# A change to a kernel

A Trainium2 kernel in raw Bass. Each change is traced through the code before it is run; then its result is given, and at the end why.

## The inputs

The reference program's inputs, by name, type and shape:

~~~text
x: float32 [50000, 256]
src: int32 [50000]
dst: int32 [50000]
edge_type_2: int32 [50000]
L0_gnn_W_rel: float32 [2, 256, 256]
L0_gnn_b_rel: float32 [2, 256]
L0_gnn_W_ih: float32 [1024, 256]
L0_gnn_b_ih: float32 [1024]
L0_gnn_b_hh: float32 [1024]
L0_gnn_W1: float32 [128, 256]
L0_gnn_b1: float32 [128]
L0_gnn_W2: float32 [128, 128]
L0_gnn_b2: float32 [128]
L0_gnn_W3: float32 [256, 128]
L0_gnn_b3: float32 [256]
~~~

## The kernel

This version passes the check below. Parts that the changes do not touch are left out, as marked.

~~~python
import concourse.bass as bass
from concourse import mybir
from contextlib import ExitStack
F32 = mybir.dt.float32
F16 = mybir.dt.float16
I32 = mybir.dt.int32
ALU = mybir.AluOpType
ACT = mybir.ActivationFunctionType
P = 128
D = 256
KH = D // P
NODES = 50000
EDGES = 50000
NUM_REL = 2
LN_EPS = 1e-5
BLOCKS = 4
ROWS = 125
COLS = EDGES // BLOCKS // ROWS
PAIR = 2 * P
BLOCK_PAIRS = (ROWS * COLS + 2 * (PAIR - 1)) // PAIR
BLOCK_TILES = 2 * BLOCK_PAIRS
BLOCK_SLOTS = BLOCK_PAIRS * PAIR
PAIRS = BLOCKS * BLOCK_PAIRS
TILES = 2 * PAIRS
PARTS = 3
SRC_LOW, DST_LOW = 5, 10
DST_HIGH = NODES.bit_length() - DST_LOW
assert max(NODES.bit_length() - SRC_LOW, SRC_LOW + DST_HIGH, DST_LOW) <= 11
BATCH = 10
BATCHES = COLS // BATCH
SPARE = 65536.0
FAR = 1.0e6
AGG_ROWS = -(-(NODES + PAIR) // P) * P
AGG_PART = AGG_ROWS // P * D
ZERO_REPS = 48
ZERO_W = AGG_PART // ZERO_REPS
assert ZERO_W * ZERO_REPS == AGG_PART
ZERO_DMAS = 6
UNIT = 512
UT = UNIT // P
UNITS = -(-NODES // UNIT)
CHUNKS = 6
WEIGHT_LOADS = 14
CHUNK_ROWS = [0, 512, 768, 128, 640, 896]
RH = D // 2
AGG_SCALE = 2.0 ** -6
class At:
    def __init__(self, j, u, unroll):
        self.j, self.u, self.unroll = j, u, unroll
    def __add__(self, off):
        return At(self.j, self.u + off, self.unroll)
    def __sub__(self, off):
        return At(self.j, self.u - off, self.unroll)
    @property
    def n(self):
        return self.j * self.unroll + self.u
    def slot(self, ring):
        assert self.unroll % ring == 0
        return self.u % ring
    def turn(self, ring):
        return self.j * (self.unroll // ring) + self.u // ring
    def within(self, count):
        return not isinstance(self.j, int) or 0 <= self.n < count
def wait_from(eng, sem, value):
    if not isinstance(value, int) or value > 0:
        eng.wait_ge(sem, value)
def run_steps(eng, first, loop_from, loop_to, last, unroll, step):
    for n in range(first, loop_from):
        step(At(0, n, unroll))
    with eng.Fori(loop_from // unroll, loop_to // unroll) as j:
        for u in range(unroll):
            step(At(j, u, unroll))
    for n in range(loop_to, last):
        step(At(0, n, unroll))
def build(nc, x, src, dst, rel, w_rel, b_rel, w_ih, b_ih, b_hh, w1, b1, w2, b2, w3, b3, out):
    ctx = ExitStack()
    with ctx:
        ctx.enter_context(nc.allow_non_contiguous_dma(reason="bias columns, once"))
        def sb(name, shape, dt=F32):
            return ctx.enter_context(nc.sbuf_tensor(name, shape, dt))
        def sem(name):
            return ctx.enter_context(nc.semaphore(name))
        bank = [ctx.enter_context(nc.psum_tensor(f"bank{i}", [P, 512], F32)) for i in range(8)]
        agg = nc.dram_tensor("agg", (AGG_ROWS, D), F32).ap()
        dst_rows = nc.dram_tensor("dst_rows", (TILES, P), F32).ap()
# ... lines 86 to 97 left out
        REL_W = KH * 2 * D
# ... lines 99 to 108 left out
        b1_col = sb("b1_col", [P, 1])
        b2_col = sb("b2_col", [P, 1])
# ... lines 111 to 129 left out
        before = sb("before", [P, 4, 2])
# ... lines 131 to 134 left out
        def tmp(name, shape, dt=F32):
            return prep_ctx.enter_context(nc.sbuf_tensor(name, shape, dt))
        upper = tmp("upper", [P, P])
        zeros = tmp("zeros", [P, ZERO_W])
# ... lines 139 to 150 left out
        parts_i = tmp("parts_i", [ROWS, PARTS, BLOCKS * COLS], I32)
        mixed_i = tmp("mixed_i", [ROWS, 2, BLOCKS * COLS], I32)
        dst_1 = tmp("dst_1", [ROWS, BLOCKS * COLS], I32)
        parts16 = tmp("parts16", [ROWS, PARTS, BLOCKS * COLS], F16)
        iota16 = tmp("iota16", [ROWS, P, BATCH], F16)
        hot_lane = tmp("hot_lane", [ROWS, 2, P, BATCH], F16)
        hot_is = tmp("hot_is", [ROWS, 2, BLOCK_TILES, BATCH], F16)
        hot_tile = tmp("hot_tile", [ROWS, 2, PARTS, BLOCK_TILES, BATCH], F16)
# ... lines 159 to 185 left out
        x1 = sb("x1", [P, UNIT])
        x1_hi = sb("x1_hi", [P, UNIT], F16)
        x1_lo = sb("x1_lo", [P, UNIT], F16)
        x2 = sb("x2", [P, UNIT])
        x2_hi = sb("x2_hi", [P, UNIT], F16)
        x2_lo = sb("x2_lo", [P, UNIT], F16)
        y = sb("y", [P, 2, UT, D])
        edges_in = sem("edges_in")
        weights_in = sem("weights_in")
        consts = sem("consts")
        zero_tile = sem("zero_tile")
        agg_zeroed = sem("agg_zeroed")
# ... lines 198 to 201 left out
        hot_is_ready = sem("hot_is_ready")
        iota_ready = sem("iota_ready")
        hot_ready = sem("hot_ready")
        hot_last_ready = sem("hot_last_ready")
        hot_used = sem("hot_used")
# ... lines 207 to 245 left out
        sum_done = sem("sum_done")
        summed_ready = sem("summed_ready")
        agg_loaded = [sem(f"agg_loaded{i}") for i in range(2)]
        x_added = [sem(f"x_added{i}") for i in range(2)]
        stored = [sem(f"stored{i}") for i in range(2)]
        row_hi_ready = sem("row_hi_ready")
        row_ready = sem("row_ready")
        row_hi_cleared = sem("row_hi_cleared")
# ... lines 254 to 263 left out
        x1_done = sem("x1_done")
        x1_f_ready = sem("x1_f_ready")
        x1_hi_ready = sem("x1_hi_ready")
        x1_ready = sem("x1_ready")
        x2_done = sem("x2_done")
        x2_f_ready = sem("x2_f_ready")
# ... lines 270 to 290 left out
        GROUPS = weight_groups()
        W_BANK = [bank[4 + g % 4] for g in range(len(GROUPS))]
        def part_view(b, lo, hi, k):
            v = b[:, lo:hi]
            return v.rearrange("p (k o) -> p k o", k=k) if k > 1 else v
        B_T, B_H, B_M, B_G = (bank[0:2], bank[2:4], bank[4:6], bank[6:8])
        N_C, N_X, N_Y = (bank[2:5], bank[5], bank[6:8])
        EDGE_RUN = dict(loop_from=8, loop_to=PAIRS - 8, unroll=4)
        NODE_RUN = dict(loop_from=4, loop_to=UNITS - 4, unroll=2)
        def unit_rows(u):
            return min(u * UNIT, NODES - UNIT) if isinstance(u, int) else u * UNIT
        def unit_view(t, u):
            return t[bass.ds(unit_rows(u), UNIT), :].rearrange("(p t) d -> p t d", t=UT)
        block = ctx.enter_context(nc.Block())
        @block.sync
        def _(sp):
            for i, t in enumerate((src, dst, rel)):
                sp.dma_start(edge_i[:, i, :, :], t.rearrange("(b p c) -> p b c", b=BLOCKS, c=COLS)).then_inc(edges_in, 16)
            for r in range(NUM_REL):
                sp.dma_start(rel_nat[:, r, :, :], w_rel[r, :, :].rearrange("(c p) i -> p c i", p=P)).then_inc(weights_in, 16)
            for c in range(CHUNKS // KH):
                row = CHUNK_ROWS[c]
                sp.dma_start(ih_nat[:, c::CHUNKS // KH, :],
                             w_ih[row:row + D, :].rearrange("(h p) i -> p h i", p=P)).then_inc(weights_in, 16)
            sp.dma_start(w1_nat[:, :], w1).then_inc(weights_in, 16)
            sp.dma_start(w2_nat[:, :], w2).then_inc(weights_in, 16)
            sp.dma_start(w3_nat[:, :, :], w3.rearrange("(c p) i -> p c i", p=P)).then_inc(weights_in, 16)
            sp.wait_ge(src_slots_ready, 1)
            def step(at):
                k = at + 6
                if k.within(PAIRS):
                    wait_from(sp, gathered[k.slot(4)], k.turn(4) * 32)
                    sp.dma_start(src_ring[:, k.slot(4), :],
                                 src_slot[:, bass.ds(k.n * 2, 2)]).then_inc(src_loaded[k.slot(4)], 16)
                k = at
                if isinstance(k.n, int) and k.n == 0:
                    sp.wait_ge(dst_row_ready, 1)
                    sp.dma_start(dst_rows.rearrange("(b t) p -> t b p", b=BLOCKS),
                                 dst_row_sb[:, :, :]).then_inc(dst_rows_stored, 16)
                    sp.wait_ge(dst_rows_stored, 16)
                if k.within(PAIRS):
                    wait_from(sp, same_ready, k.n - 3)
                    sp.dma_start(dst_ring[:, k.slot(4), :],
                                 dst_rows[bass.ds(k.n * 2, 2), :].rearrange("t p -> (t p)").partition_broadcast(P)
                                 ).then_inc(dst_loaded[k.slot(4)], 16)
            run_steps(sp, -6, last=PAIRS, step=step, **EDGE_RUN)
            sp.wait_ge(scattered, 32 * PAIRS)
            def node_step(at):
                k = at + 1
                if k.within(UNITS):
                    sp.wait_ge(row_hi_ready, k.n + 1)
                    sp.sem_inc(row_hi_cleared, 1)
                    wait_from(sp, chunk_done, (k.n - 1) * CHUNKS)
                    sp.sem_inc(row_hi_cleared, 1)
                    sp.dma_start_transpose(a_hi[:, k.slot(2), :, :, :].rearrange("p t h n -> p (t h) n"),
                                           row_hi[:, k.slot(2), :, :].rearrange("p t d -> p (t d)")
                                           ).then_inc(a_hi_turned[k.slot(2)], 16)
                    sp.wait_ge(row_ready, k.n + 1)
                    sp.sem_inc(row_cleared, 1)
                    sp.dma_start_transpose(a_lo[:, k.slot(2), :, :, :].rearrange("p t h n -> p (t h) n"),
                                           row_lo[:, k.slot(2), :, :].rearrange("p t d -> p (t d)")
                                           ).then_inc(a_lo_turned[k.slot(2)], 16)
                k = at + 3
                if k.within(UNITS):
                    wait_from(sp, row_ready, k.n - 1)
                    sp.dma_start(agg_in[:, k.slot(2), :, :], unit_view(agg, k.n)).then_inc(agg_loaded[k.slot(2)], 16)
                k = at - 3
                if k.within(UNITS):
                    sp.wait_ge(x_added[k.slot(2)], 16 * (k.turn(2) + 1))
                    if isinstance(k.n, int) and k.n == UNITS - 1:
                        sp.wait_ge(stored[(k - 1).slot(2)], 16 * ((k - 1).turn(2) + 1))
                    sp.dma_start(unit_view(out, k.n), y[:, k.slot(2), :, :]).then_inc(stored[k.slot(2)], 16)
            run_steps(sp, -3, last=UNITS + 3, step=node_step, **NODE_RUN)
            for s in range(2):
                sp.wait_ge(stored[s], 16 * len(range(s, UNITS, 2)))
        @block.gpsimd
        def _(pool):
            nc.gpsimd.iota(iotaf[:, :], [[1, P]], base=0, channel_multiplier=0,
                           allow_small_or_imprecise_dtypes=True)
            nc.gpsimd.iota(part_id[:, :], [[1, 1]], base=0, channel_multiplier=1,
                           allow_small_or_imprecise_dtypes=True)
            nc.gpsimd.iota(spare_row[:, :], [[P, 2]], base=NODES, channel_multiplier=1,
                           allow_small_or_imprecise_dtypes=True)
            nc.gpsimd.iota(pair_start[:, :, :], [[0, BLOCKS], [PAIR, BLOCK_PAIRS]], base=0, channel_multiplier=0,
                           allow_small_or_imprecise_dtypes=True)
            nc.gpsimd.memset(ones[:, :], 1.0)
            nc.gpsimd.memset(ones16[:, :], 1.0)
            nc.gpsimd.memset(eps[:, :], LN_EPS).then_inc(consts, 1)
            def times_last_part(n, q):
                pool.wait_ge(hot_is_ready, n + 1)
                wait_from(pool, hot_used, n - 1)
                nc.gpsimd.tensor_tensor(hot_tile[:, q, PARTS - 1, :, :], hot_is[:, q, :, :],
                                        parts16[:, PARTS - 1, bass.ds(n * BATCH, BATCH)].unsqueeze(1).to_broadcast(
                                            [ROWS, BLOCK_TILES, BATCH]), ALU.mult).then_inc(hot_last_ready, 1)
            times_last_part(0, 0)
            times_last_part(1, 1)
            with pool.Fori(1, BLOCKS * BATCHES // 2) as g:
                for q in range(2):
                    times_last_part(g * 2 + q, q)
            def step(at):
                k = at - 4
                if k.within(PAIRS):
                    pool.wait_ge(idx_ready, k.n + 1)
                    pool.wait_ge(summed_ready, k.n + 1)
                    if isinstance(k.n, int) and k.n == 0:
                        pool.wait_ge(agg_zeroed, 16 * ZERO_DMAS)
                    wait_from(pool, scattered, k.n * 32)
                    pool.sem_inc(scatters_cleared, 1)
                    for t in range(2):
                        nc.gpsimd.indirect_dma_start(
                            out=agg[:, :],
                            out_offset=bass.IndirectOffsetOnAxis(ap=scatter_idx[:, k.slot(4), t:t + 1], axis=0),
                            in_=summed[:, k.slot(2), t, :], in_offset=None, compute_op=ALU.add).then_inc(scattered, 16)
                k = at + 4
                if k.within(PAIRS):
                    pool.wait_ge(src_loaded[k.slot(4)], 16 * (k.turn(4) + 1))
                    wait_from(pool, normed, k.n - 3)
                    pool.sem_inc(gathers_cleared, 1)
                    for t in range(2):
                        nc.gpsimd.indirect_dma_start(
                            out=xg[:, k.slot(4), t, :], out_offset=None, in_=x[:, :],
                            in_offset=bass.IndirectOffsetOnAxis(ap=src_ring[:, k.slot(4), t:t + 1], axis=0)
                        ).then_inc(gathered[k.slot(4)], 16)
            run_steps(pool, -4, last=PAIRS + 4, step=step, **EDGE_RUN)
            def node_step(at):
                k = at - 2
                if k.within(UNITS):
                    pool.wait_ge(y_ready, k.n + 1)
                    nc.gpsimd.dma_start(out=y[:, k.slot(2), :, :], in_=unit_view(x, k.n),
                                        accum_op=ALU.add).then_inc(x_added[k.slot(2)], 16)
            run_steps(pool, 2, last=UNITS + 2, step=node_step, **NODE_RUN)
        @block.scalar
        def _(act):
            act.dma_start(brel_row[:, :], b_rel.rearrange("r d -> (r d)").partition_broadcast(2)).then_inc(weights_in, 16)
            act.dma_start(bih_col[:, :], b_ih.rearrange("(c p) -> p c", p=P)).then_inc(weights_in, 16)
            act.dma_start(bhh_col[:, :], b_hh.rearrange("(c p) -> p c", p=P)).then_inc(weights_in, 16)
            act.dma_start(b1_col[:, :], b1.rearrange("(p c) -> p c", c=1)).then_inc(weights_in, 16)
            act.dma_start(b2_col[:, :], b2.rearrange("(p c) -> p c", c=1)).then_inc(weights_in, 16)
            act.dma_start(b3_all[:, :], b3.partition_broadcast(P)).then_inc(weights_in, 16)
            act.wait_ge(zero_tile, 1)
            act.wait_ge(edges_in, 48)
            act.wait_ge(weights_in, 16 * WEIGHT_LOADS)
            agg_z = agg.rearrange("(p r) d -> p (r d)", p=P).rearrange("p (n w) -> p n w", w=ZERO_W)
            per = ZERO_REPS // ZERO_DMAS
            for i in range(ZERO_DMAS):
                act.dma_start(agg_z[:, i * per:(i + 1) * per, :],
                              zeros[:, :].unsqueeze(1).to_broadcast([P, per, ZERO_W])).then_inc(agg_zeroed, 16)
            act.wait_ge(consts, 1)
            nc.scalar.copy(iota16[:, :, :], iotaf[0:ROWS, :].unsqueeze(2).to_broadcast([ROWS, P, BATCH])).then_inc(iota_ready, 1)
            for g, (_, targets) in enumerate(GROUPS):
                act.wait_ge(w_turned, g + 1)
                for lo, hi, to_hi, _, k in targets:
                    last = nc.scalar.copy(to_hi, part_view(W_BANK[g], lo, hi, k))
                last.then_inc(w_hi, 1)
            for b in range(BLOCKS):
                act.wait_ge(block_placed, b + 1)
                nc.scalar.copy(placed[:, :, b * BLOCK_TILES:(b + 1) * BLOCK_TILES],
                               bank[b][:, 0:PARTS * BLOCK_TILES].rearrange("p (n t) -> p n t", n=PARTS)).then_inc(block_out, 1)
            def step(at):
                k = at - 4
                if k.within(PAIRS):
                    act.wait_ge(sum_done, k.n + 1)
                    wait_from(act, scattered, (k.n - 1) * 32)
                    nc.scalar.copy(summed[:, k.slot(2), :, :].rearrange("p t d -> p (t d)"),
                                   B_G[k.slot(2)][:, :]).then_inc(summed_ready, 1)
                k = at
                if k.within(PAIRS):
                    act.wait_ge(s_turned, k.n + 1)
                    nc.scalar.activation(s_hi[:, k.slot(2), :], B_T[k.slot(2)][:, :], ACT.Relu).then_inc(s_hi_ready, 1)
                k = at - 3
                if k.within(PAIRS):
                    act.wait_ge(same_before_ready, k.n + 1)
                    nc.scalar.activation(count_tmp[:, k.slot(2), 0, :], same_before[:, k.slot(2), 0, :], ACT.Copy,
                                         accum_out=before[:, k.slot(4), 0:1])
                    nc.scalar.activation(count_tmp[:, k.slot(2), 1:3, :], same_before[:, k.slot(2), 1:3, :], ACT.Copy,
                                         accum_out=before[:, k.slot(4), 1:2]).then_inc(before_ready, 1)
                k = at + 2
                if k.within(PAIRS):
                    act.wait_ge(var_ready, k.n + 1)
                    nc.scalar.activation(std[:, k.slot(2), :], mean_var[:, k.slot(4), :, 1], ACT.Sqrt,
                                         bias=eps[:, 0:1]).then_inc(std_ready, 1)
                k = at - 1
                if k.within(PAIRS):
                    act.wait_ge(h_done, k.n + 1)
                    nc.scalar.activation(h_hi[:, k.slot(2), :], B_H[k.slot(2)][:, :], ACT.Relu).then_inc(h_hi_ready, 1)
                k = at + 1
                if k.within(PAIRS):
                    act.wait_ge(shift_ready, k.n + 1)
                    for t in range(2):
                        last = nc.scalar.activation(xn[:, k.slot(2), t, :], xg[:, k.slot(4), t, :], ACT.Identity,
                                                    bias=shift[:, k.slot(2), t:t + 1], scale=rstd[:, k.slot(2), t:t + 1])
                    last.then_inc(normed, 1)
                k = at - 2
                if k.within(PAIRS):
                    act.wait_ge(m_done, k.n + 1)
                    nc.scalar.activation(m_hi[:, k.slot(2), :], B_M[k.slot(2)][:, :], ACT.Relu).then_inc(m_hi_ready, 1)
            run_steps(act, -2, last=PAIRS + 4, step=step, **EDGE_RUN)
            def gate(k, c):
                half = c // 3
                to, fn = ((g_i, ACT.Sigmoid), (g_g, ACT.Tanh), (g_o, ACT.Sigmoid))[c % 3]
                act.wait_ge(chunk_done, k.n * CHUNKS + c + 1)
                col = CHUNK_ROWS[c] // P
                nc.scalar.activation(to[:, half, :], N_C[c % 3][:, :], fn,
                                     bias=gate_b[:, col:col + 1], scale=1.0 / AGG_SCALE).then_inc(gate_ready, 1)
            def tanh_cell(k, half):
                act.wait_ge(cell_ready, k.n * KH + half + 1)
                nc.scalar.activation(tcell[:, half, :], cell[:, half, :], ACT.Tanh).then_inc(tcell_ready, 1)
            def node_step(at):
                k = at + 1
                if k.within(UNITS):
                    act.wait_ge(agg_loaded[k.slot(2)], 16 * (k.turn(2) + 1))
                    wait_from(act, a_hi_turned[k.slot(2)], 16 * k.turn(2))
                    nc.scalar.mul(row_hi[:, k.slot(2), :, :], agg_in[:, k.slot(2), :, :], AGG_SCALE).then_inc(row_hi_ready, 1)
                if at.within(UNITS):
                    for c in range(3):
                        gate(at, c)
                    tanh_cell(at, 0)
                k = at - 1
                if k.within(UNITS):
                    act.wait_ge(x1_done, k.n + 1)
                    nc.scalar.activation(x1[:, :], N_X[:, :], ACT.Relu, bias=b1_col[:, 0:1]).then_inc(x1_f_ready, 1)
                if at.within(UNITS):
                    gate(at, 3)
                if at.within(UNITS):
                    gate(at, 4)
                k = at - 1
                if k.within(UNITS):
                    act.wait_ge(x2_done, k.n + 1)
                    nc.scalar.activation(x2[:, :], N_X[:, :], ACT.Relu, bias=b2_col[:, 0:1]).then_inc(x2_f_ready, 1)
                if at.within(UNITS):
                    gate(at, 5)
                    tanh_cell(at, 1)
            run_steps(act, -1, last=UNITS + 1, step=node_step, **NODE_RUN)
        @block.vector
        def _(dve):
            done = [0]
            def chained(ins):
                done[0] += 1
                ins.then_inc(prep, 1)
                dve.wait_ge(prep, done[0])
            nc.vector.memset(zeros[:, :], 0.0).then_inc(zero_tile, 1)
            dve.wait_ge(consts, 1)
            nc.vector.tensor_scalar(ident[:, :], iotaf[:, :], part_id[:, 0:1], None, ALU.is_equal)
# ... lines 534 to 576 left out
            chained(nc.vector.tensor_scalar(tile_i[:, :, :], slot_i[:, :, :], 7, None, ALU.arith_shift_right))
            chained(nc.vector.tensor_copy(tile16[:, :], tile_i[:, :, :].rearrange("p b c -> p (b c)")))
            chained(nc.vector.tensor_scalar(tile_i[:, :, :], slot_i[:, :, :], P - 1, None, ALU.bitwise_and))
            nc.vector.tensor_copy(parts16[:, :, :], parts_i[:, :, :])
            chained(nc.vector.tensor_copy(lane16[:, :], tile_i[:, :, :].rearrange("p b c -> p (b c)")))
            for g, (_, targets) in enumerate(GROUPS):
                dve.wait_ge(w_hi, g + 1)
                for lo, hi, to_hi, to_lo, k in targets:
                    last = nc.vector.tensor_tensor(to_lo, part_view(W_BANK[g], lo, hi, k), to_hi, ALU.subtract)
                last.then_inc(w_lo, 1)
            dve.wait_ge(weights_in, 16 * WEIGHT_LOADS)
            nc.vector.tensor_tensor(gate_b[:, :], bih_col[:, :], bhh_col[:, :], ALU.add)
            chained(nc.vector.tensor_copy(brel_hi[:, :], brel_row[:, :]))
            chained(nc.vector.tensor_tensor(brel_parts[0:2, :], brel_row[:, :], brel_hi[:, :], ALU.subtract))
            nc.vector.tensor_copy(brel_parts[0:1, :], brel_hi[0:1, :]).then_inc(bias_ready, 1)
            def over(ap, width):
                return ap.unsqueeze(1).to_broadcast([ROWS, width, BATCH])
            def is_tile(n, q):
                wait_from(dve, hot_ready, n - 1)
                wait_from(dve, hot_last_ready, n - 1)
                nc.vector.tensor_tensor(hot_is[:, q, :, :], iota16[:, 0:BLOCK_TILES, :],
                                        over(tile16[:, bass.ds(n * BATCH, BATCH)], BLOCK_TILES),
                                        ALU.is_equal).then_inc(hot_is_ready, 1)
            def times_parts(n, q):
                dve.wait_ge(hot_is_ready, n + 1)
                wait_from(dve, hot_used, n - 1)
                for i in range(PARTS - 1):
                    nc.vector.tensor_tensor(hot_tile[:, q, i, :, :], hot_is[:, q, :, :],
                                            over(parts16[:, i, bass.ds(n * BATCH, BATCH)], BLOCK_TILES), ALU.mult)
                nc.vector.tensor_tensor(hot_lane[:, q, :, :], iota16[:, :, :],
                                        over(lane16[:, bass.ds(n * BATCH, BATCH)], P),
                                        ALU.is_equal).then_inc(hot_ready, 1)
# ... lines 609 to 705 left out
            run_steps(dve, -3, last=PAIRS + 3, step=step, **EDGE_RUN)
            def cell_of(k, half):
                dve.wait_ge(gate_ready, k.n * CHUNKS + half * 3 + 2)
                nc.vector.tensor_tensor(cell[:, half, :], g_i[:, half, :], g_g[:, half, :], ALU.mult).then_inc(cell_ready, 1)
            def hidden(k, half):
                dve.wait_ge(tcell_ready, k.n * KH + half + 1)
                nc.vector.tensor_tensor(hn[:, half, :], g_o[:, half, :], tcell[:, half, :], ALU.mult).then_inc(hn_f_ready, 1)
            def hidden_hi(k, half):
                dve.wait_ge(hn_f_ready, k.n * KH + half + 1)
                nc.vector.tensor_copy(hn_hi[:, k.slot(2), half, :], hn[:, half, :]).then_inc(hn_hi_ready, 1)
            def hidden_lo(k, half):
                dve.wait_ge(hn_hi_ready, k.n * KH + half + 1)
                nc.vector.tensor_tensor(hn_lo[:, k.slot(2), half, :], hn[:, half, :], hn_hi[:, k.slot(2), half, :],
                                        ALU.subtract).then_inc(hn_ready, 1)
            def result(k, part):
                rows = slice(part * UT // 2, (part + 1) * UT // 2)
                if part == 0:
                    dve.wait_ge(y_done, k.n + 1)
                    wait_from(dve, stored[k.slot(2)], 16 * k.turn(2))
                ins = nc.vector.tensor_tensor(y[:, k.slot(2), rows, :],
                                              N_Y[part][:, :].rearrange("p (t d) -> p t d", t=UT // 2),
                                              b3_all[:, :].unsqueeze(1).to_broadcast([P, UT // 2, D]), ALU.add)
                if part == 1:
                    ins.then_inc(y_ready, 1)
            def node_step(at):
                k = at + 1
                if k.within(UNITS):
                    dve.wait_ge(row_hi_ready, k.n + 1)
                    wait_from(dve, a_lo_turned[k.slot(2)], 16 * k.turn(2))
                    nc.vector.scalar_tensor_tensor(out=row_lo[:, k.slot(2), :, :], in0=agg_in[:, k.slot(2), :, :],
                                                   scalar=AGG_SCALE, in1=row_hi[:, k.slot(2), :, :],
                                                   op0=ALU.mult, op1=ALU.subtract).then_inc(row_ready, 1)
                if at.within(UNITS):
                    cell_of(at, 0)
                if (at - 2).within(UNITS):
                    result(at - 2, 0)
                if at.within(UNITS):
                    hidden(at, 0)
                if (at - 2).within(UNITS):
                    result(at - 2, 1)
                if at.within(UNITS):
                    hidden_hi(at, 0)
                k = at - 1
                if k.within(UNITS):
                    dve.wait_ge(x1_f_ready, k.n + 1)
                    nc.vector.tensor_copy(x1_hi[:, :], x1[:, :]).then_inc(x1_hi_ready, 1)
                if at.within(UNITS):
                    hidden_lo(at, 0)
                if k.within(UNITS):
                    dve.wait_ge(x1_hi_ready, k.n + 1)
                    nc.vector.tensor_tensor(x1_lo[:, :], x1[:, :], x1_hi[:, :], ALU.subtract).then_inc(x1_ready, 1)
                if at.within(UNITS):
                    cell_of(at, 1)
                k = at - 1
                if k.within(UNITS):
                    dve.wait_ge(x2_f_ready, k.n + 1)
                    nc.vector.tensor_copy(x2_hi[:, :], x2[:, :]).then_inc(x2_hi_ready, 1)
                    dve.wait_ge(x2_hi_ready, k.n + 1)
                    nc.vector.tensor_tensor(x2_lo[:, :], x2[:, :], x2_hi[:, :], ALU.subtract).then_inc(x2_ready, 1)
                if at.within(UNITS):
                    hidden(at, 1)
                    hidden_hi(at, 1)
                    hidden_lo(at, 1)
            run_steps(dve, -1, last=UNITS + 2, step=node_step, **NODE_RUN)
        @block.tensor
        def _(pe):
            pe.wait_ge(ident_ready, 1)
            pe.wait_ge(totals_ready, 1)
            nc.tensor.matmul(bank[0][:, 0:2 * BLOCKS], upper[0:ROWS, :], row_total[:, :], start=True, stop=True)
            nc.tensor.matmul(bank[0][:, 2 * BLOCKS:4 * BLOCKS], ones[0:ROWS, :], row_total[:, :],
                             start=True, stop=True).then_inc(prefix_ready, 1)
            pe.wait_ge(weights_in, 16 * WEIGHT_LOADS)
            for g, (blocks, _) in enumerate(GROUPS):
                wait_from(pe, w_lo, g - 3)
                for i, w in enumerate(blocks):
                    last = nc.tensor.transpose(W_BANK[g][:, i * P:(i + 1) * P], w, ident[:, :])
                last.then_inc(w_turned, 1)
            def place(n, b, q):
                pe.wait_ge(hot_ready, n + 1)
                pe.wait_ge(hot_last_ready, n + 1)
                for c in range(BATCH):
                    last = nc.tensor.matmul(bank[b][:, 0:PARTS * BLOCK_TILES], hot_lane[:, q, :, c],
                                            hot_tile[:, q, :, :, c].rearrange("p n t -> p (n t)"), start=False, stop=False)
                last.then_inc(hot_used, 1)
            def clear(b, start):
                return nc.tensor.matmul(bank[b][:, 0:PARTS * BLOCK_TILES], zeros[:, 0:P],
                                        zeros[:, 0:PARTS * BLOCK_TILES], start=start, stop=not start)
            pe.wait_ge(zero_tile, 1)
            pe.wait_ge(prefix_read, 1)
            for b in range(BLOCKS):
                clear(b, True)
                with pe.Fori(b * BATCHES // 2, (b + 1) * BATCHES // 2) as g:
                    for q in range(2):
                        place(g * 2 + q, b, q)
                clear(b, False).then_inc(block_placed, 1)
            pe.wait_ge(w_lo, len(GROUPS))
            pe.wait_ge(dst_slots_ready, 1)
            for b in range(BLOCKS):
# ... lines 804 to 809 left out
            def products(parts):
                (a_h, a_l), (b_h, b_l) = parts
                return (a_h, b_h), (a_l, b_h), (a_h, b_l)
            def step(at):
                older, newer = (at - 2).within(PAIRS), (at - 1).within(PAIRS)
                rel_of = {}
# ... lines 816 to 876 left out
            def chunk(k, c):
                wait_from(pe, gate_ready, k.n * CHUNKS + c - 2)
                if c == 0:
                    pe.wait_ge(a_hi_turned[k.slot(2)], 16 * (k.turn(2) + 1))
                    pe.wait_ge(a_lo_turned[k.slot(2)], 16 * (k.turn(2) + 1))
                todo = []
                for kk in range(KH):
                    w = [ihT[:, kk, s, c * P:(c + 1) * P] for s in range(2)]
                    v = [t[:, k.slot(2), :, kk, :] for t in (a_hi, a_lo)]
                    todo += products((w, v))
                for i, (lhs, rhs) in enumerate(todo):
                    last = nc.tensor.matmul(N_C[c % 3][:, :], lhs, rhs, start=i == 0, stop=i == len(todo) - 1)
                last.then_inc(chunk_done, 1)
            def mlp1(k):
                pe.wait_ge(hn_ready, (k.n + 1) * KH)
                wait_from(pe, x2_f_ready, k.n)
                todo = []
                for kk in range(KH):
                    w = [w1T[:, s, kk * RH:(kk + 1) * RH] for s in range(2)]
                    v = [t[:, k.slot(2), kk, :] for t in (hn_hi, hn_lo)]
                    todo += products((w, v))
                for i, (lhs, rhs) in enumerate(todo):
                    last = nc.tensor.matmul(N_X[:, :], lhs, rhs, start=i == 0, stop=i == len(todo) - 1)
                last.then_inc(x1_done, 1)
            def mlp2(k):
                pe.wait_ge(x1_ready, k.n + 1)
                todo = products(([w2T[:, s, :] for s in range(2)], (x1_hi[:, :], x1_lo[:, :])))
                for i, (lhs, rhs) in enumerate(todo):
                    last = nc.tensor.matmul(N_X[:, :], lhs, rhs, start=i == 0, stop=i == len(todo) - 1)
                last.then_inc(x2_done, 1)
            def mlp3(k):
                pe.wait_ge(x2_ready, k.n + 1)
                wait_from(pe, y_ready, k.n)
                for t in range(UT):
                    v = [u[:, t * P:(t + 1) * P] for u in (x2_hi, x2_lo)]
                    todo = products((v, [w3T[:, s, :] for s in range(2)]))
                    for i, (lhs, rhs) in enumerate(todo):
                        last = nc.tensor.matmul(N_Y[t // 2][:, (t % 2) * D:(t % 2 + 1) * D], lhs, rhs,
                                                start=i == 0, stop=i == len(todo) - 1)
                last.then_inc(y_done, 1)
            def node_step(at):
                now, last, older = at.within(UNITS), (at - 1).within(UNITS), (at - 2).within(UNITS)
                if now:
                    chunk(at, 0)
                    chunk(at, 1)
                if older:
                    mlp3(at - 2)
                if now:
                    chunk(at, 2)
                if last:
                    mlp1(at - 1)
                if now:
                    chunk(at, 3)
                if now:
                    chunk(at, 4)
                if last:
                    mlp2(at - 1)
                if now:
                    chunk(at, 5)
            run_steps(pe, 0, last=UNITS + 2, step=node_step, **NODE_RUN)
_INS = ['x', 'src', 'dst', 'edge_type_2', 'L0_gnn_W_rel', 'L0_gnn_b_rel', 'L0_gnn_W_ih', 'L0_gnn_b_ih',
        'L0_gnn_b_hh', 'L0_gnn_W1', 'L0_gnn_b1', 'L0_gnn_W2', 'L0_gnn_b2', 'L0_gnn_W3', 'L0_gnn_b3']
def kernel(**inputs):
# ... lines 940 to 945 left out
    for name in _INS:
        a = _np.ascontiguousarray(inputs[name])
        arrays[f"in_{name}"] = a
        args.append(nc.dram_tensor(f"in_{name}", a.shape, _mybir.dt.from_np(a.dtype), kind="ExternalInput").ap())
    args.append(nc.dram_tensor("out_0", (NODES, D), _mybir.dt.float32, kind="ExternalOutput").ap())
# ... lines 951 to 954 left out
~~~

## The check

Each version is built for the chip and then run in the instruction-level simulator with its race detector on. The run must end, and the outputs must be finite and agree with the reference within bounds. A version can fail by a data race, a semaphore race, a deadlock, NaN or inf, wrong values, a read of memory that it has not written, or a refusal by the build. The simulator fills memory that was never written with NaN and refuses most reads of bytes that still belong to an earlier tile.

## Change 1, to the kernel above

~~~diff
--- before.py
+++ after.py
@@ -26,7 +26,7 @@
 SRC_LOW, DST_LOW = 5, 10
 DST_HIGH = NODES.bit_length() - DST_LOW
 assert max(NODES.bit_length() - SRC_LOW, SRC_LOW + DST_HIGH, DST_LOW) <= 11
-BATCH = 10
+BATCH = 4
 BATCHES = COLS // BATCH
 SPARE = 65536.0
 FAR = 1.0e6
@@ -44,6 +44,7 @@
 CHUNK_ROWS = [0, 512, 768, 128, 640, 896]
 RH = D // 2
 AGG_SCALE = 2.0 ** -6
+Y_SLOTS = 4
 class At:
     def __init__(self, j, u, unroll):
         self.j, self.u, self.unroll = j, u, unroll
@@ -151,7 +152,8 @@
         parts_i = tmp("parts_i", [ROWS, PARTS, BLOCKS * COLS], I32)
         mixed_i = tmp("mixed_i", [ROWS, 2, BLOCKS * COLS], I32)
         dst_1 = tmp("dst_1", [ROWS, BLOCKS * COLS], I32)
-        parts16 = tmp("parts16", [ROWS, PARTS, BLOCKS * COLS], F16)
+        parts16 = tmp("parts16", [ROWS, PARTS - 1, BLOCKS * COLS], F16)
+        last_part = tmp("last_part", [ROWS, BLOCKS * COLS])
         iota16 = tmp("iota16", [ROWS, P, BATCH], F16)
         hot_lane = tmp("hot_lane", [ROWS, 2, P, BATCH], F16)
         hot_is = tmp("hot_is", [ROWS, 2, BLOCK_TILES, BATCH], F16)
@@ -189,7 +191,7 @@
         x2 = sb("x2", [P, UNIT])
         x2_hi = sb("x2_hi", [P, UNIT], F16)
         x2_lo = sb("x2_lo", [P, UNIT], F16)
-        y = sb("y", [P, 2, UT, D])
+        y = sb("y", [P, Y_SLOTS, UT, D])
         edges_in = sem("edges_in")
         weights_in = sem("weights_in")
         consts = sem("consts")
@@ -246,8 +248,8 @@
         sum_done = sem("sum_done")
         summed_ready = sem("summed_ready")
         agg_loaded = [sem(f"agg_loaded{i}") for i in range(2)]
-        x_added = [sem(f"x_added{i}") for i in range(2)]
-        stored = [sem(f"stored{i}") for i in range(2)]
+        x_added = [sem(f"x_added{i}") for i in range(Y_SLOTS)]
+        stored = [sem(f"stored{i}") for i in range(Y_SLOTS)]
         row_hi_ready = sem("row_hi_ready")
         row_ready = sem("row_ready")
         row_hi_cleared = sem("row_hi_cleared")
@@ -294,9 +296,9 @@
             v = b[:, lo:hi]
             return v.rearrange("p (k o) -> p k o", k=k) if k > 1 else v
         B_T, B_H, B_M, B_G = (bank[0:2], bank[2:4], bank[4:6], bank[6:8])
-        N_C, N_X, N_Y = (bank[2:5], bank[5], bank[6:8])
+        N_X1, N_C, N_X2, N_Y = (bank[1], bank[2:5], bank[5], bank[6:8])
         EDGE_RUN = dict(loop_from=8, loop_to=PAIRS - 8, unroll=4)
-        NODE_RUN = dict(loop_from=4, loop_to=UNITS - 4, unroll=2)
+        NODE_RUN = dict(loop_from=4, loop_to=UNITS - 6, unroll=4)
         def unit_rows(u):
             return min(u * UNIT, NODES - UNIT) if isinstance(u, int) else u * UNIT
         def unit_view(t, u):
@@ -315,6 +317,14 @@
             sp.dma_start(w1_nat[:, :], w1).then_inc(weights_in, 16)
             sp.dma_start(w2_nat[:, :], w2).then_inc(weights_in, 16)
             sp.dma_start(w3_nat[:, :, :], w3.rearrange("(c p) i -> p c i", p=P)).then_inc(weights_in, 16)
+            sp.wait_ge(zero_tile, 1)
+            sp.wait_ge(edges_in, 48)
+            sp.wait_ge(weights_in, 16 * WEIGHT_LOADS)
+            agg_z = agg.rearrange("(p r) d -> p (r d)", p=P).rearrange("p (n w) -> p n w", w=ZERO_W)
+            per = ZERO_REPS // ZERO_DMAS
+            for i in range(ZERO_DMAS):
+                sp.dma_start(agg_z[:, i * per:(i + 1) * per, :],
+                              zeros[:, :].unsqueeze(1).to_broadcast([P, per, ZERO_W])).then_inc(agg_zeroed, 16)
             sp.wait_ge(src_slots_ready, 1)
             def step(at):
                 k = at + 6
@@ -354,15 +364,15 @@
                 if k.within(UNITS):
                     wait_from(sp, row_ready, k.n - 1)
                     sp.dma_start(agg_in[:, k.slot(2), :, :], unit_view(agg, k.n)).then_inc(agg_loaded[k.slot(2)], 16)
-                k = at - 3
-                if k.within(UNITS):
-                    sp.wait_ge(x_added[k.slot(2)], 16 * (k.turn(2) + 1))
+                k = at - 4
+                if k.within(UNITS):
+                    sp.wait_ge(x_added[k.slot(Y_SLOTS)], 16 * (k.turn(Y_SLOTS) + 1))
                     if isinstance(k.n, int) and k.n == UNITS - 1:
-                        sp.wait_ge(stored[(k - 1).slot(2)], 16 * ((k - 1).turn(2) + 1))
-                    sp.dma_start(unit_view(out, k.n), y[:, k.slot(2), :, :]).then_inc(stored[k.slot(2)], 16)
-            run_steps(sp, -3, last=UNITS + 3, step=node_step, **NODE_RUN)
-            for s in range(2):
-                sp.wait_ge(stored[s], 16 * len(range(s, UNITS, 2)))
+                        sp.wait_ge(stored[(k - 1).slot(Y_SLOTS)], 16 * ((k - 1).turn(Y_SLOTS) + 1))
+                    sp.dma_start(unit_view(out, k.n), y[:, k.slot(Y_SLOTS), :, :]).then_inc(stored[k.slot(Y_SLOTS)], 16)
+            run_steps(sp, -3, last=UNITS + 4, step=node_step, **NODE_RUN)
+            for s in range(Y_SLOTS):
+                sp.wait_ge(stored[s], 16 * len(range(s, UNITS, Y_SLOTS)))
         @block.gpsimd
         def _(pool):
             nc.gpsimd.iota(iotaf[:, :], [[1, P]], base=0, channel_multiplier=0,
@@ -376,17 +386,6 @@
             nc.gpsimd.memset(ones[:, :], 1.0)
             nc.gpsimd.memset(ones16[:, :], 1.0)
             nc.gpsimd.memset(eps[:, :], LN_EPS).then_inc(consts, 1)
-            def times_last_part(n, q):
-                pool.wait_ge(hot_is_ready, n + 1)
-                wait_from(pool, hot_used, n - 1)
-                nc.gpsimd.tensor_tensor(hot_tile[:, q, PARTS - 1, :, :], hot_is[:, q, :, :],
-                                        parts16[:, PARTS - 1, bass.ds(n * BATCH, BATCH)].unsqueeze(1).to_broadcast(
-                                            [ROWS, BLOCK_TILES, BATCH]), ALU.mult).then_inc(hot_last_ready, 1)
-            times_last_part(0, 0)
-            times_last_part(1, 1)
-            with pool.Fori(1, BLOCKS * BATCHES // 2) as g:
-                for q in range(2):
-                    times_last_part(g * 2 + q, q)
             def step(at):
                 k = at - 4
                 if k.within(PAIRS):
@@ -416,8 +415,8 @@
                 k = at - 2
                 if k.within(UNITS):
                     pool.wait_ge(y_ready, k.n + 1)
-                    nc.gpsimd.dma_start(out=y[:, k.slot(2), :, :], in_=unit_view(x, k.n),
-                                        accum_op=ALU.add).then_inc(x_added[k.slot(2)], 16)
+                    nc.gpsimd.dma_start(out=y[:, k.slot(Y_SLOTS), :, :], in_=unit_view(x, k.n),
+                                        accum_op=ALU.add).then_inc(x_added[k.slot(Y_SLOTS)], 16)
             run_steps(pool, 2, last=UNITS + 2, step=node_step, **NODE_RUN)
         @block.scalar
         def _(act):
@@ -427,14 +426,6 @@
             act.dma_start(b1_col[:, :], b1.rearrange("(p c) -> p c", c=1)).then_inc(weights_in, 16)
             act.dma_start(b2_col[:, :], b2.rearrange("(p c) -> p c", c=1)).then_inc(weights_in, 16)
             act.dma_start(b3_all[:, :], b3.partition_broadcast(P)).then_inc(weights_in, 16)
-            act.wait_ge(zero_tile, 1)
-            act.wait_ge(edges_in, 48)
-            act.wait_ge(weights_in, 16 * WEIGHT_LOADS)
-            agg_z = agg.rearrange("(p r) d -> p (r d)", p=P).rearrange("p (n w) -> p n w", w=ZERO_W)
-            per = ZERO_REPS // ZERO_DMAS
-            for i in range(ZERO_DMAS):
-                act.dma_start(agg_z[:, i * per:(i + 1) * per, :],
-                              zeros[:, :].unsqueeze(1).to_broadcast([P, per, ZERO_W])).then_inc(agg_zeroed, 16)
             act.wait_ge(consts, 1)
             nc.scalar.copy(iota16[:, :, :], iotaf[0:ROWS, :].unsqueeze(2).to_broadcast([ROWS, P, BATCH])).then_inc(iota_ready, 1)
             for g, (_, targets) in enumerate(GROUPS):
@@ -442,6 +433,18 @@
                 for lo, hi, to_hi, _, k in targets:
                     last = nc.scalar.copy(to_hi, part_view(W_BANK[g], lo, hi, k))
                 last.then_inc(w_hi, 1)
+            def times_last_part(n, q):
+                act.wait_ge(hot_is_ready, n + 1)
+                wait_from(act, hot_used, n - 1)
+                for c in range(BATCH):
+                    last = nc.scalar.activation(hot_tile[:, q, PARTS - 1, :, c], hot_is[:, q, :, c], ACT.Copy,
+                                                scale=last_part[:, bass.ds(n * BATCH + c, 1)])
+                last.then_inc(hot_last_ready, 1)
+            for n in range(2):
+                times_last_part(n, n % 2)
+            with act.Fori(1, BLOCKS * BATCHES // 2) as g:
+                for q in range(2):
+                    times_last_part(g * 2 + q, q)
             for b in range(BLOCKS):
                 act.wait_ge(block_placed, b + 1)
                 nc.scalar.copy(placed[:, :, b * BLOCK_TILES:(b + 1) * BLOCK_TILES],
@@ -504,21 +507,19 @@
                 if at.within(UNITS):
                     for c in range(3):
                         gate(at, c)
+                k = at - 1
+                if k.within(UNITS):
+                    act.wait_ge(x1_done, k.n + 1)
+                    nc.scalar.activation(x1[:, :], N_X1[:, :], ACT.Relu, bias=b1_col[:, 0:1]).then_inc(x1_f_ready, 1)
+                if at.within(UNITS):
                     tanh_cell(at, 0)
+                    for c in range(3, CHUNKS):
+                        gate(at, c)
                 k = at - 1
                 if k.within(UNITS):
-                    act.wait_ge(x1_done, k.n + 1)
-                    nc.scalar.activation(x1[:, :], N_X[:, :], ACT.Relu, bias=b1_col[:, 0:1]).then_inc(x1_f_ready, 1)
+                    act.wait_ge(x2_done, k.n + 1)
+                    nc.scalar.activation(x2[:, :], N_X2[:, :], ACT.Relu, bias=b2_col[:, 0:1]).then_inc(x2_f_ready, 1)
                 if at.within(UNITS):
-                    gate(at, 3)
-                if at.within(UNITS):
-                    gate(at, 4)
-                k = at - 1
-                if k.within(UNITS):
-                    act.wait_ge(x2_done, k.n + 1)
-                    nc.scalar.activation(x2[:, :], N_X[:, :], ACT.Relu, bias=b2_col[:, 0:1]).then_inc(x2_f_ready, 1)
-                if at.within(UNITS):
-                    gate(at, 5)
                     tanh_cell(at, 1)
             run_steps(act, -1, last=UNITS + 1, step=node_step, **NODE_RUN)
         @block.vector
@@ -577,7 +578,8 @@
             chained(nc.vector.tensor_scalar(tile_i[:, :, :], slot_i[:, :, :], 7, None, ALU.arith_shift_right))
             chained(nc.vector.tensor_copy(tile16[:, :], tile_i[:, :, :].rearrange("p b c -> p (b c)")))
             chained(nc.vector.tensor_scalar(tile_i[:, :, :], slot_i[:, :, :], P - 1, None, ALU.bitwise_and))
-            nc.vector.tensor_copy(parts16[:, :, :], parts_i[:, :, :])
+            nc.vector.tensor_copy(parts16[:, :, :], parts_i[:, 0:PARTS - 1, :])
+            nc.vector.tensor_copy(last_part[:, :], parts_i[:, PARTS - 1, :])
             chained(nc.vector.tensor_copy(lane16[:, :], tile_i[:, :, :].rearrange("p b c -> p (b c)")))
             for g, (_, targets) in enumerate(GROUPS):
                 dve.wait_ge(w_hi, g + 1)
@@ -600,9 +602,10 @@
             def times_parts(n, q):
                 dve.wait_ge(hot_is_ready, n + 1)
                 wait_from(dve, hot_used, n - 1)
-                for i in range(PARTS - 1):
-                    nc.vector.tensor_tensor(hot_tile[:, q, i, :, :], hot_is[:, q, :, :],
-                                            over(parts16[:, i, bass.ds(n * BATCH, BATCH)], BLOCK_TILES), ALU.mult)
+                nc.vector.tensor_tensor(hot_tile[:, q, 0:PARTS - 1, :, :],
+                                        hot_is[:, q, :, :].unsqueeze(1).to_broadcast([ROWS, PARTS - 1, BLOCK_TILES, BATCH]),
+                                        parts16[:, :, bass.ds(n * BATCH, BATCH)].unsqueeze(2).to_broadcast(
+                                            [ROWS, PARTS - 1, BLOCK_TILES, BATCH]), ALU.mult)
                 nc.vector.tensor_tensor(hot_lane[:, q, :, :], iota16[:, :, :],
                                         over(lane16[:, bass.ds(n * BATCH, BATCH)], P),
                                         ALU.is_equal).then_inc(hot_ready, 1)
@@ -719,13 +722,13 @@
                                         ALU.subtract).then_inc(hn_ready, 1)
             def result(k, part):
                 rows = slice(part * UT // 2, (part + 1) * UT // 2)
-                if part == 0:
+                if part == 1:
                     dve.wait_ge(y_done, k.n + 1)
-                    wait_from(dve, stored[k.slot(2)], 16 * k.turn(2))
-                ins = nc.vector.tensor_tensor(y[:, k.slot(2), rows, :],
+                    wait_from(dve, stored[k.slot(Y_SLOTS)], 16 * k.turn(Y_SLOTS))
+                ins = nc.vector.tensor_tensor(y[:, k.slot(Y_SLOTS), rows, :],
                                               N_Y[part][:, :].rearrange("p (t d) -> p t d", t=UT // 2),
                                               b3_all[:, :].unsqueeze(1).to_broadcast([P, UT // 2, D]), ALU.add)
-                if part == 1:
+                if part == 0:
                     ins.then_inc(y_ready, 1)
             def node_step(at):
                 k = at + 1
@@ -735,38 +738,36 @@
                     nc.vector.scalar_tensor_tensor(out=row_lo[:, k.slot(2), :, :], in0=agg_in[:, k.slot(2), :, :],
                                                    scalar=AGG_SCALE, in1=row_hi[:, k.slot(2), :, :],
                                                    op0=ALU.mult, op1=ALU.subtract).then_inc(row_ready, 1)
+                if (at - 3).within(UNITS):
+                    result(at - 3, 0)
                 if at.within(UNITS):
                     cell_of(at, 0)
-                if (at - 2).within(UNITS):
-                    result(at - 2, 0)
+                k = at - 1
+                if k.within(UNITS):
+                    dve.wait_ge(x1_f_ready, k.n + 1)
+                    nc.vector.tensor_copy(x1_hi[:, :], x1[:, :]).then_inc(x1_hi_ready, 1)
+                    dve.wait_ge(x1_hi_ready, k.n + 1)
+                    nc.vector.tensor_tensor(x1_lo[:, :], x1[:, :], x1_hi[:, :], ALU.subtract).then_inc(x1_ready, 1)
                 if at.within(UNITS):
                     hidden(at, 0)
+                    hidden_hi(at, 0)
+                    cell_of(at, 1)
                 if (at - 2).within(UNITS):
                     result(at - 2, 1)
                 if at.within(UNITS):
-                    hidden_hi(at, 0)
-                k = at - 1
-                if k.within(UNITS):
-                    dve.wait_ge(x1_f_ready, k.n + 1)
-                    nc.vector.tensor_copy(x1_hi[:, :], x1[:, :]).then_inc(x1_hi_ready, 1)
-                if at.within(UNITS):
                     hidden_lo(at, 0)
-                if k.within(UNITS):
-                    dve.wait_ge(x1_hi_ready, k.n + 1)
-                    nc.vector.tensor_tensor(x1_lo[:, :], x1[:, :], x1_hi[:, :], ALU.subtract).then_inc(x1_ready, 1)
-                if at.within(UNITS):
-                    cell_of(at, 1)
-                k = at - 1
                 if k.within(UNITS):
                     dve.wait_ge(x2_f_ready, k.n + 1)
                     nc.vector.tensor_copy(x2_hi[:, :], x2[:, :]).then_inc(x2_hi_ready, 1)
+                if at.within(UNITS):
+                    hidden(at, 1)
+                if k.within(UNITS):
                     dve.wait_ge(x2_hi_ready, k.n + 1)
                     nc.vector.tensor_tensor(x2_lo[:, :], x2[:, :], x2_hi[:, :], ALU.subtract).then_inc(x2_ready, 1)
                 if at.within(UNITS):
-                    hidden(at, 1)
                     hidden_hi(at, 1)
                     hidden_lo(at, 1)
-            run_steps(dve, -1, last=UNITS + 2, step=node_step, **NODE_RUN)
+            run_steps(dve, -1, last=UNITS + 3, step=node_step, **NODE_RUN)
         @block.tensor
         def _(pe):
             pe.wait_ge(ident_ready, 1)
@@ -794,9 +795,14 @@
             pe.wait_ge(prefix_read, 1)
             for b in range(BLOCKS):
                 clear(b, True)
-                with pe.Fori(b * BATCHES // 2, (b + 1) * BATCHES // 2) as g:
+                first, end = b * BATCHES, (b + 1) * BATCHES
+                if first % 2:
+                    place(first, b, 1)
+                with pe.Fori((first + 1) // 2, end // 2) as g:
                     for q in range(2):
                         place(g * 2 + q, b, q)
+                if end % 2:
+                    place(end - 1, b, 0)
                 clear(b, False).then_inc(block_placed, 1)
             pe.wait_ge(w_lo, len(GROUPS))
             pe.wait_ge(dst_slots_ready, 1)
@@ -889,20 +895,21 @@
                 last.then_inc(chunk_done, 1)
             def mlp1(k):
                 pe.wait_ge(hn_ready, (k.n + 1) * KH)
-                wait_from(pe, x2_f_ready, k.n)
+                wait_from(pe, x1_f_ready, k.n)
                 todo = []
                 for kk in range(KH):
                     w = [w1T[:, s, kk * RH:(kk + 1) * RH] for s in range(2)]
                     v = [t[:, k.slot(2), kk, :] for t in (hn_hi, hn_lo)]
                     todo += products((w, v))
                 for i, (lhs, rhs) in enumerate(todo):
-                    last = nc.tensor.matmul(N_X[:, :], lhs, rhs, start=i == 0, stop=i == len(todo) - 1)
+                    last = nc.tensor.matmul(N_X1[:, :], lhs, rhs, start=i == 0, stop=i == len(todo) - 1)
                 last.then_inc(x1_done, 1)
             def mlp2(k):
                 pe.wait_ge(x1_ready, k.n + 1)
+                wait_from(pe, x2_f_ready, k.n)
                 todo = products(([w2T[:, s, :] for s in range(2)], (x1_hi[:, :], x1_lo[:, :])))
                 for i, (lhs, rhs) in enumerate(todo):
-                    last = nc.tensor.matmul(N_X[:, :], lhs, rhs, start=i == 0, stop=i == len(todo) - 1)
+                    last = nc.tensor.matmul(N_X2[:, :], lhs, rhs, start=i == 0, stop=i == len(todo) - 1)
                 last.then_inc(x2_done, 1)
             def mlp3(k):
                 pe.wait_ge(x2_ready, k.n + 1)
@@ -917,22 +924,17 @@
             def node_step(at):
                 now, last, older = at.within(UNITS), (at - 1).within(UNITS), (at - 2).within(UNITS)
                 if now:
-                    chunk(at, 0)
-                    chunk(at, 1)
-                if older:
-                    mlp3(at - 2)
-                if now:
-                    chunk(at, 2)
+                    for c in range(4):
+                        chunk(at, c)
                 if last:
                     mlp1(at - 1)
                 if now:
-                    chunk(at, 3)
-                if now:
-                    chunk(at, 4)
+                    for c in range(4, CHUNKS):
+                        chunk(at, c)
+                if older:
+                    mlp3(at - 2)
                 if last:
                     mlp2(at - 1)
-                if now:
-                    chunk(at, 5)
             run_steps(pe, 0, last=UNITS + 2, step=node_step, **NODE_RUN)
 _INS = ['x', 'src', 'dst', 'edge_type_2', 'L0_gnn_W_rel', 'L0_gnn_b_rel', 'L0_gnn_W_ih', 'L0_gnn_b_ih',
         'L0_gnn_b_hh', 'L0_gnn_W1', 'L0_gnn_b1', 'L0_gnn_W2', 'L0_gnn_b2', 'L0_gnn_W3', 'L0_gnn_b3']
~~~

### Trace

1. Hunks, in order.
 - `BATCH` 10 to 4: `BATCHES` = 100 // 4 = 25. It resizes `iota16`, `hot_lane`, `hot_is`, `hot_tile`.
 - `Y_SLOTS = 4`: `y`, `x_added`, `stored` get four slots.
 - `parts16` keeps two parts; `last_part` (F32, [125, 400]) is new.
 - PSUM: `N_X1` = bank 1, `N_X2` = bank 5. `NODE_RUN`: unroll 4, end `UNITS - 6`.
 - Zeroing of `agg` moves from ACT to SP.
 - SP stores unit `at - 4`; the tail and final waits follow.
 - `times_last_part` moves from Pool to ACT, as four activations.
 - Pool accumulates into four `y` slots.
 - ACT node order: x1 moves before `tanh_cell(at, 0)`, x2 after gate 5.
 - DVE: `last_part` copy, fused `times_parts`, `result` split into part 1 at `at - 2` and part 0 at `at - 3`.
 - PE: `place` handles odd ends; the mlp waits and the node order change.

2. Batches. `first, end` are 0,25; 25,50; 50,75; 75,100. Block 0: Fori(0,12) gives n=0..23, then `place(24, b, 0)`. Block 1: `place(25, b, 1)`, Fori(13,25) gives 26..49. Block 2: Fori(25,37) gives 50..73, then 74 in slot 0. Block 3: 75 in slot 1, Fori(38,50) gives 76..99. Each n is placed once with q = n % 2. ACT does 0, 1, then Fori(1,50): 2..99, also parity q. The DVE driving loop is left out, so its trips cannot be checked.

3. Do hot buffers still turn over safely? ACT waits `hot_is_ready` n+1 and `hot_used` n-1, so place n-2 is complete before slot q is rewritten. `is_tile` waits `hot_last_ready` n-1 before it rewrites `hot_is`. The increment sits on the last of four activations on a strict FIFO engine. PE waits both `hot_ready` and `hot_last_ready`. DVE writes parts 0..1 and ACT writes part 2, which are disjoint bytes.

4. `last_part`: the writer is a DVE `tensor_copy`, followed by the chained `lane16` copy and many DVE operations before `hot_is_ready`. ACT therefore reads it written. The column is n*4+c, at most 399 of 400. The scale operand is [125,1] F32; per-partition pointer scales are legal on ScalarE. The Trainium skill does not say whether a register-held offset in that operand, or `ACT.Copy` with it, meets a builder rule; that stays a residual risk. The product of a 0/1 mask and an integer of at most 11 bits is exact in F16.

5. Fused multiply: output [125,2,100,4]; in0 steps (0,4,1), in1 steps (400,0,1). That is three free dims on each operand. "DVE: scalar operands, raw-bit mode, write accounting and state across instructions" in the Trainium skill gives tensor_tensor three 3-D patterns, the partition being carried apart. Shapes match and both inputs start at partition 0.

6. Space. `BLOCK_TILES` = 100. Prep: iota16 -1536, hot_lane -3072, hot_is -2400, hot_tile -7200, parts16 -800, last_part +1600, so prep shrinks. `y` grows from 8192 to 16384 bytes per partition. Most other buffers and the scope of `prep_ctx` are left out, so the total cannot be formed. Four semaphores are added; that count cannot be formed either.

7. Zeroing on SP. It waits `zero_tile`, `edges_in` 48, and `weights_in` 224. SP issues 2+3+3 = 8 weight loads before that wait and ACT issues 6 with no wait in front: 14*16 = 224, so SP passes. `agg_zeroed` reaches 96 and Pool waits for 96 before the first scatter. What did ACT lose? Its `weights_in` wait covered `b1_col` and `b2_col`. PE waits `weights_in` before the transposes, and ACT waits `w_turned`, so the columns have landed. `edges_in` reaches ACT through DVE's `hot_is_ready`; ACT reads no `zeros`.

8. Pool lost its hot waits. Its gathers wait `src_loaded`, which SP issues after `src_slots_ready`. The scatter waits are unchanged. ACT's `block_out` now comes after all 100 batches. Does PE need it earlier? Blocks use banks 0..3 separately and `place` has no such wait. A DVE wait would lie in left-out lines.

9. Node loop. `UNITS` = 98; steps 4..91 are j=1..22, tail from 92. SP's highest look-ahead in the loop is 94, and its lowest store is 0. For unit 4 in ring 4: slot 0, turn 1. SP ends at step 101 (unit 97), DVE at 100 (`result(97, 0)`), PE at 99 (`mlp3(97)`). Final waits are 25, 25, 24, 24 times 16. Unit 97 overlaps unit 96 in `out`; SP waits `stored[0]` at 400, which is unit 96.

10. Is half of `y` published early? `result(k, 1)` waits `y_done` k+1 and `stored[k%4]` at 16*turn, then part 0 follows one step later on DVE and increments `y_ready`. So the count means both halves. `mlp3(k+1)` waits `y_ready` k+1, so banks 6 and 7 are both read first. Unit 4 waits 16 on `stored[0]`, unit 0's store. `x_added[0]` cannot gain unit 4's increments before that store, so each wait has one meaning.

11. Cycle check at middle step s=10. PE: chunks 0..3 of 10, mlp1(9), chunks 4,5, mlp3(8), mlp2(9). chunk 3 needs gate 0 of 10. mlp1(9) needs `hn_ready` 20 from DVE step 9. ACT: gates 0..2, x1(9), `tanh_cell` 0, gates 3..5, x2(9). DVE: result(7,0), cell 0, x1 split, hidden 0, cell 1 (gate_ready 65), result(8,1). That last waits mlp3(8), which needs x2_ready(8) from step 9, y_ready 8 from result(7,0) just before, and PE's chunk 5, which needs gate 2 only. mlp2(9) needs x1_ready(9), issued before result(8,1). Then x2(9), hidden 1. No arrow returns. SP at step 10 stores unit 6, accumulated after result(6,0) of DVE step 9; also forward.

12. Reused buffers. `g_o[:, 0]`: ACT's `tanh_cell(s, 1)` waits cell(s,1), issued after hidden(s,0), before gate 2 of s+1. `g_o[:, 1]`: gate 5 of s+1 follows x1(s), whose mlp1 waits both `hn_ready` of s. `hn_hi` slot: DVE has waited x1_f_ready of s-1, past mlp1(s-2). `x1_hi`, `x1_lo`: x2_f_ready(s-2) was waited in step s-1, so mlp2(s-2) had read them. `x2_hi`: mlp3(s-2) precedes mlp2(s-1) on PE, whose matmuls complete in order. `x1`: mlp1(s-1) waits the end of DVE step s-1, past `x1_lo` of s-2. `x2`: mlp2(s-1) waits x1_ready from step s, past `x2_lo` of s-2.

13. Bank 1 for `N_X1` was `B_T[1]` in the edge phase. mlp1(0) waits `hn_ready` 2, which needs DVE and ACT past all their edge steps. Later mlp1(k) waits `x1_f_ready` k, so ACT has read bank 1. mlp2(k) waits `x2_f_ready` k for bank 5. Chunks use banks 2..4 and each group starts with `start` set, so the banks are separate.

14. Weighing. No fault found in printed lines. The riskiest new access is ACT's `last_part` scale with its write into `hot_tile`, closed by `act.wait_ge(hot_is_ready, n + 1)` and `wait_from(act, hot_used, n - 1)`. Unseen remain the DVE batch loop, the space total and the builder's view of the moving scale pointer. The forecast is a pass.

Verdict before the run: it passes the check (chance of passing: 77 in 100).

### Result

The version passed the check. It also gave the right result on a Trainium2 chip.

## Why change 1 passed

A near version failed with a data race:

~~~text
RaceCondition: Single-core race (core 0)
WRITE(out_0) without proper synchronization with prior op WRITE(out_0) that updates stored0 to 400, but this WRITE only waited on stored0 >= 384. Both are SDMA packets (numbered per (queue, engine) ring, over the whole run, in the order their producers registered them): prior is packets on HWDGE queue of SP (qSPDynamicHW) engines 0,1,2,3,4,5,6,7,8,9,10,11,12,13,14,15 (#808 on engine 0); current is packets on HWDGE queue of SP (qSPDynamicHW) engines 0,1,2,3,4,5,6,7,8,9,10,11,12,13,14,15 (#809 on engine 0): the two DMAs spray these bytes over their engines differently (or the simulator does not  [cut]
[cut]
~~~

From that version to this one:

~~~diff
--- before.py
+++ after.py
@@ -368,4 +368,6 @@
                 if k.within(UNITS):
                     sp.wait_ge(x_added[k.slot(Y_SLOTS)], 16 * (k.turn(Y_SLOTS) + 1))
+                    if isinstance(k.n, int) and k.n == UNITS - 1:
+                        sp.wait_ge(stored[(k - 1).slot(Y_SLOTS)], 16 * ((k - 1).turn(Y_SLOTS) + 1))
                     sp.dma_start(unit_view(out, k.n), y[:, k.slot(Y_SLOTS), :, :]).then_inc(stored[k.slot(Y_SLOTS)], 16)
             run_steps(sp, -3, last=UNITS + 4, step=node_step, **NODE_RUN)
~~~

Units 96 and 97 are the only two that write the same rows of `out`. With 98 units, `min(u * UNIT, NODES - UNIT)` starts unit 97 at row 49488, while unit 96 covers 49152 to 49663, so 176 rows are shared. Both stores leave on SP's queue. The Trainium skill's page "DMA: Bandwidth & Descriptors" says one queue does not order completions and that only the full semaphore count shows that data has landed.

The line that holds is `sp.wait_ge(stored[(k - 1).slot(Y_SLOTS)], 16 * ((k - 1).turn(Y_SLOTS) + 1))`. For k = 97 it waits `stored[0]` >= 400, which is unit 96's completion (slot 0, turn 24). The guard is met because step 101 lies in the Python tail, where `k.n` is an int.

The near version lacked exactly these two lines. Its message names a write of `out_0` whose prior write raises `stored0` to 400, with only 384 waited. 384 is the earlier reuse wait for unit 96's `y` slot in `result`, 16 * 24. The kernel before the change had the same wait with ring 2.

Both units derive the shared rows from the same `agg` and `x`, so the bytes are likely equal. What that race would do on a chip was not run.

The trace in hindsight. The forecast was right. Step 9 decided it: "Unit 97 overlaps unit 96 in `out`; SP waits `stored[0]` at 400" is the ordering the near version lost. Step 14 named the ACT `last_part` scale as the riskiest access and did not rank the overlap, although step 9 had closed it. The pass settles the doubts about the moving scale pointer with `ACT.Copy` (step 4), the space and semaphore totals (step 6) and the unseen DVE batch loop (steps 2 and 8) for this build; the chip run agrees.

To carry over. When a store ring's slots or tail steps change and the last unit is clamped onto its neighbour's rows, recompute which semaphore and count mark the neighbour's store, and check that the later store waits for it even on the same DMA queue.
